# A change to a kernel

A Trainium2 kernel in raw Bass. Each change is traced through the code before it is run; then its result is given, and at the end why.

## The kernel

This version passes the check below. Parts that the changes do not touch are left out, as marked.

~~~python
from contextlib import ExitStack
import concourse.bass as bass
from concourse import mybir
F32 = mybir.dt.float32
F16 = mybir.dt.float16
I32 = mybir.dt.int32
I16 = mybir.dt.int16
U32 = mybir.dt.uint32
ALU = mybir.AluOpType
ACT = mybir.ActivationFunctionType
AX_X = mybir.AxisListType.X
P = 128
EPS = 1e-5
SQUARES = 10
# ... lines 15 to 20 stand in the diff
ALL_ONE = dict(allow_small_or_imprecise_dtypes=True)
class Count:
    def __init__(self):
        self.n = 0
    def up(self, by=1):
        self.n += by
        return self.n
def gnn_moe_kernel(nc, x, x_cols, x_cols_last, src, dst, w_root, w_neigh, b_gnn, rw1, rb1, rw2, rb2,
                   ew1, eb1, ew2, eb2, ew3, eb3, out):
    N, D = x.shape
    E = src.shape[0]
    NE, _, HID = ew1.shape
    RH = rw1.shape[1]
    KD = D // P
    KH = HID // P
# ... lines 36 to 46 left out
    RT = P // R8
    GG = -(-((TH * P + 2 * NB * (R8 - 1)) // R8) // P)
    HI = GG * R8
    UNIT, UNITS = 2, 4
    assert UNIT * UNITS == RT and UNIT == 2
    NT = ((E + NB * (R8 - 1)) // R8 + NB * (UNIT - 1) + RT - UNIT) // RT
    MIX = NB
    PER = (NT - MIX) // MIX
    STEP_ROWS, STEP_COLS = MIX + 1, PER + UNITS
    order = [t for q in range(MIX) for t in (*range(NT - 1 - PER * q, NT - 1 - PER * (q + 1), -1), q)]
# ... lines 57 to 61 left out
    steps = [(g, t, u) for g, t in enumerate(order) for u in (range(UNITS) if t < MIX else (None,))]
    NSTEP = len(steps)
# ... lines 64 to 66 left out
    W1 = D + 2
    W2 = 2 * D
# ... lines 69 to 74 left out
    SLOTS = 24
    RING = (16, 12)
    BT = 13
    BY_BN, XSET = 25, 4
# ... lines 79 to 86 left out
    HR, XS = 1, 3
    YB, YG, XR = 4, 6, 4
    SPREAD = 64
    IN_PASS, PIECE = 10, 8
# ... lines 91 to 93 left out
    with ExitStack() as ctx:
        def sb(name, shape, dt=F32):
            return ctx.enter_context(nc.sbuf_tensor(name, shape, dt))
        def sem(name):
            return ctx.enter_context(nc.semaphore(name))
# ... lines 99 to 147 left out
        rows1 = arena[:, 0:SLOTS * W1].rearrange("p (r w) -> p r w", w=W1)
# ... lines 149 to 156 left out
        ident = sb("ident", [P, P])
        below = sb("below", [P, P])
        ones = sb("ones", [P, P])
# ... lines 160 to 168 left out
        stats = sb("stats", [P, NB, 6])
# ... lines 170 to 190 left out
        banks = ctx.enter_context(nc.psum_tensor("ps", [P, 8 * 512], F32))
        ps = [banks[:, i * 512:(i + 1) * 512] for i in range(8)]
# ... lines 193 to 241 left out
        groups = [range(g, min(g + GROUP, NB)) for g in range(0, NB, GROUP)]
# ... lines 243 to 255 left out
        REC = W12 + KH * D + D
# ... lines 257 to 277 left out
        r1 = carve(KD, RH)
        r2 = carve(NE)
        NBR = 2 * NE * KH + 1
        bias_rows = carve(P)[0:NBR, :]
        row_b2 = carve(NE)[0:1, :]
        wide_b2 = carve(NE)
        bias_cols = carve(NBR)
        br1 = bias_cols[:, 2 * NE * KH:NBR]
# ... lines 286 to 323 left out
        h_again = late[:, 0:HR * GROUP * D].rearrange("p (r b d) -> p r b d", r=HR, b=GROUP)
        row_b3 = late[0:1, GROUP * D + D:GROUP * D + D + NE * D]
        rh = late[:, HR * GROUP * D:HR * GROUP * D + GROUP * P]
        x1 = by_block[:, :, 0:D]
        xn = by_block[:, :, D:W2]
# ... lines 329 to 367 left out
        s_v = sem("vector_step")
# ... lines 369 to 399 left out
        s_row = [sem(f"row_in_{i}") for i in range(max(RING))]
        s_hot = [sem(f"edge_hot_made_{i}") for i in (1, 2)]
        s_sum = [sem(f"tile_summed_{i}") for i in (1, 2)]
        s_add = [sem(f"tile_added_{i}") for i in (1, 2)]
# ... lines 404 to 410 left out
        s_hin = [sem(f"h_again_{i}") for i in range(HR)]
        s_xin = [sem(f"x_again_{i}") for i in range(XS)]
        s_u = sem("half_product")
# ... lines 414 to 416 left out
        s_stat = sem("x1_stats_made")
        s_rw = sem("router_weights_in")
        s_ew = sem("expert_weights_in")
        s_bT = sem("biases_turned")
        s_pad = sem("route_constants_set")
        s_even = sem("half_width_tables_made")
        s_b3 = sem("last_bias_spread_by_pe")
        s_b3a = sem("last_bias_kept")
# ... lines 425 to 431 left out
        s_rha = sem("router_hidden_made")
        s_lg = sem("logits_summed")
        s_lga = sem("logits_made")
# ... lines 435 to 471 left out
        def sp_edges(e):
# ... lines 473 to 502 left out
            e.dma_start(acc[:, NB * W2 - over:NB * W2], local[:, 0:over]).then_inc(s_cleared, 16)
        def sp_x_rows(e, i):
            blocks, at_ = x_sets[i], i % 3 * XSET
# ... lines 506 to 601 left out
        def pe_edges(e):
# ... lines 603 to 650 left out
            e.matmul(ps[7][:, 0:NB2], ones[0:NB2, :], ends_t[0:NB2, :], start=True, stop=True).then_inc(s_unit_sum, 1)
# ... lines 652 to 680 left out
        def pe_centre(e, k):
# ... lines 682 to 685 left out
            out_ = ps[k].rearrange("p (m n) -> p m n", m=2)
# ... lines 687 to 709 left out
        def act_edges(e):
            for i in range(2):
                e.wait_ge(s_bkt_t, i + 1)
                e.activation(bucket_t[0:TC, i * 512:(i + 1) * 512], ps[i][0:TC, :], ACT.Copy).then_inc(s_bkt_c, 1)
# ... lines 714 to 716 left out
            for b in range(NB):
# ... lines 718 to 722 left out
                if not by_pool(b):
# ... lines 724 to 726 left out
                    e.activation(aside[made % 2], bucket_h, ACT.Abs, bias=minus[:, b:b + 1]).then_inc(s_aside, 1)
# ... lines 728 to 730 left out
                    e.activation(mask[b % MR], aside[made % 2], ACT.Relu, bias=ones[:, 0:1], scale=-1.0).then_inc(s_maska, 1)
# ... lines 732 to 748 left out
        def act_stats(e, i):
# ... lines 750 to 752 left out
            for b in blocks:
                row = x_rows[:, x_slot[b], :]
                e.activation(row, row, ACT.Copy, accum_out=stats[:, b, 0:1]).then_inc(s_asum, 1)
            sums = (i - bn_sets) * (XSET + 1) + XSET
            e.wait_ge(s_asum, sums)
            e.activation(mv[:, b0:b0 + n, 0], stats[:, b0:b0 + n, 0], ACT.Copy, scale=-1.0 / D).then_inc(s_asum, 1)
            e.wait_ge(s_asum, sums + 1)
            for b in blocks:
                row = x_rows[:, x_slot[b], :]
                e.activation(row, row, ACT.Square, bias=mv[:, b, 0:1], accum_out=stats[:, b, 1:2]).then_inc(s_asq, 1)
        def act_centred(e):
            e.wait_ge(s_unit_sum, 2)
            for k in range(KD):
                e.activation(both[:, :, k, :], ps[k].rearrange("p (m n) -> p m n", m=2), ACT.Copy).then_inc(s_wca, 1)
        def act_z(e, b):
# ... lines 768 to 772 left out
            e.activation(z_rows[:, b % ZR, :], ps[2 + b % 2][:, 0:D], ACT.Copy, scale=rstd[:, b:b + 1]).then_inc(s_z, 1)
        def z_written(i):
            return s_zout[i % 2], 16 * (i // 2 + 1)
        def act_low(e, c):
# ... lines 777 to 779 left out
            e.activation(lowpart[:, c % 2, :], ps[4 + c % 2][:, HI:2 * HI], ACT.Copy).then_inc(s_lowp, 1)
        def dve_edges(e):
# ... lines 782 to 902 left out
            e.tensor_scalar(ends_t[0:NB2, :], ident[0:NB2, 0:NB2], end_of, None, ALU.mult).then_inc(s_jump, 1)
# ... lines 904 to 906 left out
            for k in range(TW // BT):
# ... lines 908 to 919 left out
                for i, part, u in ((0, high, BY_ACT), (1, low, 0)):
                    e.tensor_tensor(paired(hot_col[:, r, u:BT, i, :]), paired(is_col[:, r, u:BT, :]),
                                    across(part, t0 + u, BT - u, HI), ALU.mult).then_inc(s_hcold, 1)
# ... lines 923 to 936 left out
        def dve_segments(e):
# ... lines 938 to 952 left out
            e.tensor_scalar(seg_i[:, :], seg[:, :], float(NB - 1), float(W2), ALU.min, ALU.mult).then_inc(s_seg, 1)
        def dve_units(e):
# ... lines 955 to 961 left out
            e.tensor_scalar(diag[0:NB2, :], ident[0:NB2, 0:NB2], key[0:NB2, :], None, ALU.mult).then_inc(s_unit, 1)
# ... lines 963 to 975 left out
        def dve_regions(e):
# ... lines 977 to 988 left out
            e.tensor_tensor(is_end[0:NB2, :], ident[0:NB2, NB - 1:NB], ident[0:NB2, NB2 - 1:NB2], ALU.add).then_inc(s_v, 1)
            e.wait_ge(s_v, v.up(5))
            e.tensor_tensor(spare_t[0:NB2, :], spare_t[0:NB2, :], wide(is_end[0:NB2, :]), ALU.mult).then_inc(s_v, 1)
            e.tensor_scalar(to_first, to_first, -float(RT), float(NT * RT), ALU.mult, ALU.add).then_inc(s_v, 1)
# ... lines 993 to 1059 left out
        def sp_list(e, i, a, z):
# ... lines 1061 to 1064 left out
            if z > whole:
                e.dma_start(loaded_tiles[0:rest, i, whole, :], tiles_of[i][whole * P:NT, :]).then_inc(came, 16)
        def dve_rsqrt(e, b0, n, made=s_v):
            var, guess, part = (nsc[:, i, b0:b0 + n] for i in range(3))
# ... lines 1069 to 1072 left out
            for shift_by, factor in ((5.0, 1.0), (0.5625, -0.5 * 0.375 ** 3)):
                e.wait_ge(s_v, v.up())
                e.tensor_tensor(part, guess, guess, ALU.mult).then_inc(s_v, 1)
                e.wait_ge(s_v, v.up())
                e.scalar_tensor_tensor(part, part, factor, var, ALU.mult, ALU.mult).then_inc(s_v, 1)
                if factor == 1.0:
                    e.wait_ge(s_v, v.up())
                    e.scalar_tensor_tensor(part, part, -10.0 / 3.0, part, ALU.add, ALU.mult).then_inc(s_v, 1)
                e.wait_ge(s_v, v.up())
                out_ = guess if factor == 1.0 else rstd[:, b0:b0 + n]
                e.scalar_tensor_tensor(out_, part, shift_by, guess, ALU.add, ALU.mult).then_inc(
# ... lines 1084 to 1086 left out
        def dve_stat(e, b):
            if b % XSET == 0:
                e.wait_ge(*x_rows_in(b // XSET))
            e.bn_stats(stats[:, b, :], x_rows[:, x_slot[b], :]).then_inc(s_bn, 1)
        def dve_variance(e):
            e.wait_ge(s_bn, BY_BN)
            for b in range(BY_BN):
                e.bn_aggr(mv[:, b, :], stats[:, b, :]).then_inc(s_v, 1)
            e.wait_ge(s_v, v.up(BY_BN))
            e.tensor_scalar(nsc[:, 0, 0:BY_BN], mv[:, 0:BY_BN, 1], EPS, None, ALU.add).then_inc(s_var, 1)
        def dve_nodes(e):
# ... lines 1098 to 1104 left out
            e.memset(rows1[:, :, D:W1], 1.0).then_inc(s_one, 1)
# ... lines 1106 to 1111 left out
        def dve_index(e, a, z):
# ... lines 1113 to 1117 left out
            from_, to_ = (0, whole * P) if a else (whole * P, NT)
            e.wait_ge(s_v, v.n)
            if a:
                e.wait_ge(s_region, 12)
                e.tensor_copy(aside_t, ci[:, 0:MIX]).then_inc(s_v, 1)
# ... lines 1123 to 1125 left out
                e.tensor_tensor(ci[:, 0:MIX], ci[:, 0:MIX], aside_t, ALU.add).then_inc(s_v, 1)
# ... lines 1127 to 1131 left out
            v.up()
        STRIDE, ROOT_AT = 6, 4
        def beside(g):
            b, at_ = divmod(g, STRIDE)
# ... lines 1136 to 1142 stand in the diff
            slot = slot_of(k, i)
            earlier_pass = len(range(slot, NT, RING[0])) if i else 0
            return s_row[slot], 16 * (earlier_pass + k // RING[i] + 1)
        def pool_pass(e, i):
# ... lines 1147 to 1154 left out
            for g, t in enumerate(order):
                slot = slot_of(g, i)
                if g >= RING[i]:
                    e.wait_ge(s_sum[i], first[g - RING[i] + 1])
                if i == 0 and t < whole * P and min(order[0:g]) >= whole * P:
                    e.wait_ge(s_idx, 2)
                row = rows2[:, slot, :] if i else rows1[:, slot, 0:D]
                e.indirect_dma_start(out=row, out_offset=None, in_=table,
                                     in_offset=bass.IndirectOffsetOnAxis(ap=idx[:, t:t + 1], axis=0)
                                     ).then_inc(s_row[slot], 16)
# ... lines 1165 to 1168 left out
        def act_pass_1(e):
            e.wait_ge(s_rP, 1)
            e.activation(bias_all, ps[6][:, 0:D], ACT.Copy).then_inc(s_rA, 1)
            for b in range(NB):
                row = pre[:, b % PR, :]
                e.wait_ge(s_pre, b + 1)
                e.activation(row, row, ACT.Relu).then_inc(s_h, 1)
                e.wait_ge(s_h, b + 1)
                e.activation(by_block[:, b, 0:D], row, ACT.Copy, scale=deg[:, b:b + 1]).then_inc(s_half, 1)
        def act_pass_2(e):
            for g in range(NT):
                slot, sq = slot_of(g, 1), RING[1] + g % SQUARES
                e.wait_ge(*landed(g, 1))
                if g >= SQUARES:
                    e.wait_ge(s_sum[1], first[g - SQUARES + 1])
                e.activation(rows2[:, sq, :], rows2[:, slot, :], ACT.Square).then_inc(s_sq, 1)
                if g == SPREAD:
                    act_spread(e)
# ... lines 1187 to 1200 stand in the diff
                    moving = rows2[part, slot:sq + 1:sq - slot, :]
                    out_ = out_.rearrange("p (a w) -> p a w", a=2)
                e.matmul(out_, hot[part, g % HOTS, :], moving, start=True, stop=True).then_inc(s_sum[i], 1)
                if s + 1 == first[g + 1]:
                    if i and g == SPREAD:
                        pe_spread(e)
                    if i:
                        for stage in beside_pe.get(g, ()):
# ... lines 1209 to 1211 left out
        def dve_places(a):
            z = min(NSTEP, a + OFFS)
            _, places = nc.values_load_multi_w_load_instructions(
                offs[0:1, a:z], engines=[mybir.EngineType.DVE], min_val=0, max_val=(NB - 1) * W2,
# ... lines 1216 to 1228 stand in the diff
                    for stage in h_at.get(s, ()):
                        dve_h(e, *stage)
# ... lines 1231 to 1237 stand in the diff
                    g, t, _ = steps[s]
                    if i:
                        e.wait_ge(s_sq, g + 1)
                    else:
                        e.wait_ge(*landed(g, 0))
                    e.tensor_scalar(hot[:, g % HOTS, :], iota[:, :], local[:, t:t + 1], None,
                                    ALU.is_equal).then_inc(s_hot[i], 1)
                if a >= 0:
# ... lines 1246 to 1252 stand in the diff
                e.matmul(ps[6][:, 0:D], ones[0:1, :], bg[:, :], start=True, stop=True).then_inc(s_rP, 1)
            if b >= 2:
                e.wait_ge(s_rA, b)
# ... lines 1256 to 1264 left out
        position = {t: g for g, t in enumerate(order)}
        most_whole = (E + (NB - 1) * (R8 - 1)) // P
        def complete_at(r):
            if r == NB - 1:
                return NT - 1
            whole_tiles = range(NT - (r + 1) * most_whole // (NB - 1), NT)
            return max(position[t] for t in (*whole_tiles, *range(r + 1)))
# ... lines 1272 to 1285 left out
        def dve_h(e, g, stage, r=None):
            b0, z = groups[g][0], groups[g][-1] + 1
            if stage == "degree":
                e.wait_ge(s_add[0], first[complete_at(z - 1) + 1])
                e.tensor_copy(deg[:, b0:z], by_block[:, b0:z, D]).then_inc(s_v, 1)
                v.up()
            elif stage == "divisor":
                e.wait_ge(s_v, v.n)
                e.tensor_scalar(rden[:, b0:z], deg[:, b0:z], 1.0, None, ALU.max).then_inc(s_v, 1)
                e.memset(by_block[:, b0:z, D:W1], 0.0).then_inc(s_v, 1)
# ... lines 1296 to 1301 left out
            else:
                if r == b0:
# ... lines 1304 to 1307 left out
                    if g >= 2:
                        e.wait_ge(s_hout[g % 2], h_written(g - 2))
                        e.wait_ge(s_half, groups[g - 2][-1] + 1)
# ... lines 1311 to 1319 left out
        def sp_block(r):
            return nc.values_load(perm[0:1, r:r + 1], engines=[mybir.EngineType.SP], min_val=0,
                                  max_val=(NB - (1 if r == NB - 1 else 2)) * D,
                                  skip_runtime_bounds_check_because="the last block has the last rank")
# ... lines 1324 to 1330 left out
        def half_of(g):
            return range(-(-len(groups[g]) // 2))
        def pair_of(g, h):
# ... lines 1334 to 1382 stand in the diff
                ticks.setdefault(t, []).append(stage)
            def x1_slowly(pair, t):
                for g in pair:
                    put(t, "x1", g)
                    for h in half_of(g):
# ... lines 1388 to 1393 stand in the diff
                    span_no[g] = len(span_of)
                span_of[pair[0]] = (groups[pair[0]][0], sum(len(groups[g]) for g in pair))
                put(t, "route", pair[0], 0)
                put(t, "route", pair[0], 1)
                t += 1
                for g in pair:
                    for h in half_of(g):
                        put(t, "norm", g, h)
                        put(t + 2, "flip", g, h)
                        t += 1
                    for step in (3, 4, 5):
                        put(t + step - 1, "route", g, step)
                    put(t + 5, "best", g)
                return t + 6
# ... lines 1408 to 1415 stand in the diff
                    put(t + 1, "lanes", s, q)
                    put(t + 2, "places", s, q)
                    t += 2
                put(t + 1, "sort", s, 12)
                return t + 2
            def gates_of(s, t):
                for i, step in enumerate((13, 14, 15)):
                    put(t + i, "sort", s, step)
                return t + 3
            t = gates_of(0, 2)
            t = x1_slowly([IN_PASS + 1], t)
            t = route_slowly([IN_PASS, IN_PASS + 1], t)
            t = x1_slowly([IN_PASS + 2], t)
            t = route_slowly([IN_PASS + 2], t)
            t = sort_slowly(1, t)
            assert t <= tile0[1] - AHEAD, (t, tile0[1])
# ... lines 1432 to 1488 left out
        def sp_records(e):
# ... lines 1490 to 1493 left out
            e.dma_start(bias_rows[0:NE * KH, :], eb1.rearrange("e (k p) -> (e k) p", p=P)).then_inc(s_rw, 16)
            e.dma_start(bias_rows[NE * KH:2 * NE * KH, :], eb2.rearrange("e (k p) -> (e k) p", p=P)).then_inc(s_rw, 16)
            e.dma_start(bias_rows[2 * NE * KH:NBR, :], rb1.rearrange("(a n) -> a n", a=1)).then_inc(s_rw, 16)
            e.dma_start(row_b2, rb2.rearrange("(a n) -> a n", a=1)).then_inc(s_rw, 16)
            e.dma_start(r1, rw1.rearrange("(k p) n -> p k n", p=P)).then_inc(s_rw, 16)
# ... lines 1499 to 1504 left out
            e.wait_ge(s_b3, 1 + NE)
# ... lines 1506 to 1512 left out
        def sp_h_again(e, g):
            b0, n = groups[g][0], len(groups[g])
            if g >= HR:
                e.wait_ge(s_u, g - HR + 1)
            for j in range(n):
                e.dma_start(h_again[:, g % HR, j, :], rows_of(h_table, sp_block(b0 + j))).then_inc(s_hin[g % HR], 16)
        def x_in(g):
            return s_xin[g % XS], 16 * sum(len(groups[k]) for k in range(g % XS, g + 1, XS))
        def h_in(g):
            return s_hin[g % HR], 16 * sum(len(groups[k]) for k in range(g % HR, g + 1, HR))
        def sp_x_again(e, g):
# ... lines 1524 to 1527 left out
            if g < NG - 1:
                for r in groups[g]:
                    e.dma_start(xn[:, r, :], rows_of(x, sp_block(r))).then_inc(s_xin[g % XS], 16)
            else:
                e.wait_ge(s_vv, NG + 1)
                e.dma_start(xn[0:LAST, b0, :], x[b0 * P:N, :]).then_inc(s_xin[g % XS], 16)
# ... lines 1534 to 1551 left out
        def sp_xn(e, g):
            b0, n = groups[g][0], len(groups[g])
            e.wait_ge(s_xn2, b0 + n)
            e.dma_start(xn_table[b0 * P:(b0 + n) * P, :].rearrange("(b p) d -> p b d", p=P),
                        xn[:, b0:b0 + n, :]).then_inc(s_xnout2[g % 2], 16)
# ... lines 1557 to 1559 left out
        def sp_store(e, b0, b1):
            for r in range(b0, b1):
                if r < NB - 1:
                    e.dma_start(rows_of(out, sp_block(r)), x1[:, r, :]).then_inc(s_out, 16)
                else:
                    e.dma_start(out[r * P:N, :], x1[0:LAST, r, :]).then_inc(s_out, 16)
# ... lines 1566 to 1590 left out
        def pool_fetch(e, k):
# ... lines 1592 to 1598 left out
            else:
                e.wait_ge(s_rh, IN_PASS)
# ... lines 1601 to 1617 left out
        def dve_last(e):
            e.wait_ge(s_add[1], NSTEP)
            place_of = {}
            for stage, n, *step in plan:
                dve_stage(e, stage, n, *step)
                if stage == "weights":
# ... lines 1624 to 1627 left out
                    if n == 0:
                        e.wait_ge(s_b3a, 4 + NE)
# ... lines 1630 to 1632 left out
                elif stage == "lift":
                    b, i = dense_tiles[n % DENSE * NE + n // DENSE]
                    e.wait_ge(s_v, v.n)
                    at_ = i * REC + W12 + KH * D
# ... lines 1637 to 1640 left out
                elif stage == "finish" and n >= XT:
# ... lines 1642 to 1646 left out
                    e.scalar_tensor_tensor(x1[:, b, :], ps[3][:, 0:D], dense_gate[:, b - NB + DENSE, i:i + 1],
                                           x1[:, b, :], ALU.mult, ALU.add).then_inc(s_y, 1)
# ... lines 1649 to 1657 left out
                elif stage == "back":
                    e.wait_ge(s_back[n % (YG // 2)], 16 * (n // (YG // 2) + 1))
                    for c in range(2):
                        i = 2 * n + c
                        if i:
                            e.wait_ge(s_acc, i)
                        e.scalar_tensor_tensor(x1[:, n, :], y_in[:, i % YG, :], gate[:, c, n:n + 1], x1[:, n, :],
# ... lines 1665 to 1671 stand in the diff
                dve_route(e, n, step[0])
            elif stage == "best":
                dve_best(e, n)
            elif stage == "sort":
                dve_sort(e, n, step[0])
            elif stage == "tiles":
# ... lines 1678 to 1688 stand in the diff
                e.wait_ge(s_vv, NG)
                e.memset(q_part, 0.0).then_inc(s_vv, 1)
        def dve_x1(e, g):
            b0, n = groups[g][0], len(groups[g])
# ... lines 1693 to 1701 stand in the diff
                if step == 0:
                    e.wait_ge(s_stat, b0 + n)
                    for b in range(b0, b0 + n):
                        e.bn_aggr(mv[:, b, :], stats[:, b, :]).then_inc(s_v, 1)
# ... lines 1706 to 1712 left out
            if step == 5:
                b0, n = groups[g][0], len(groups[g])
                e.wait_ge(s_lg, g + 1)
                if g == 0:
                    e.wait_ge(s_pad, 2)
                    e.wait_ge(s_b3a, 4 + NE)
                e.tensor_tensor(logits[:, b0:b0 + n, 0:NE],
                                ps[6][:, 0:n * TOP_PAD].rearrange("p (i m) -> p i m", m=TOP_PAD)[:, :, 0:NE],
                                wide_b2.unsqueeze(1).to_broadcast([P, n, NE]), ALU.add).then_inc(s_lga, 1)
        def dve_best(e, g):
            b0, n = groups[g][0], len(groups[g])
            e.wait_ge(s_lga, g + 1)
# ... lines 1725 to 1734 left out
        def dve_sort(e, s, step):
# ... lines 1736 to 1744 left out
            prev, own, tiles, upto_t, first_t, off = (ex[:, i, :] for i in range(6))
# ... lines 1746 to 1786 left out
            elif step == 5:
# ... lines 1788 to 1796 left out
                e.tensor_copy(tiles, ex_i).then_inc(s_v, 1)
                e.wait_ge(s_v, v.up())
                e.tensor_tensor_scan(upto_t, tiles, tiles, 0.0, ALU.add, ALU.bypass).then_inc(s_v, 1)
                e.wait_ge(s_v, v.up())
                e.tensor_tensor(first_t, upto_t, tiles, ALU.subtract).then_inc(s_v, 1)
# ... lines 1802 to 1804 left out
            elif step == 6:
                e.tensor_tensor(plc, cum_, tot, ALU.subtract).then_inc(s_v, 1)
                e.wait_ge(s_v, v.up())
                e.tensor_tensor(plc, plc, off.unsqueeze(2).to_broadcast(by_expert), ALU.add).then_inc(s_v, 1)
# ... lines 1809 to 1814 stand in the diff
                for c in range(2):
                    e.tensor_reduce(spot[:, c, 0:n], is_[c].rearrange("p a b -> p b a"), AX_X, ALU.add).then_inc(s_v, 1)
                e.wait_ge(s_v, v.up(2))
            elif step == 7:
# ... lines 1819 to 1821 left out
                e.wait_ge(s_v, v.up())
                e.tensor_copy(lane_of_two[:, :, 0:n, :], parts.unsqueeze(3).to_broadcast([P, 2, n, 2])).then_inc(s_v, 1)
                e.wait_ge(s_v, v.up())
# ... lines 1825 to 1834 stand in the diff
                                ALU.mult).then_inc(s_rec, 1)
            elif step == 12:
                e.wait_ge(s_tokp, piece0[s] + pieces[s])
# ... lines 1838 to 1856 left out
        def dve_tiles(e, s, q):
# ... lines 1858 to 1869 left out
            e.tensor_scalar(lanes, blocks_, lane_no, None, ALU.mult).then_inc(s_v, 1)
# ... lines 1871 to 1882 left out
        def dve_dense_gates(e):
            shape = [P, DENSE, NE]
            for c, out_ in enumerate((dense_gate, dense_part)):
                e.tensor_tensor(out_, iota[:, 0:NE].unsqueeze(1).to_broadcast(shape),
                                chosen[:, c, NB - DENSE:NB].unsqueeze(2).to_broadcast(shape), ALU.is_equal).then_inc(s_v, 1)
            e.wait_ge(s_v, v.up(2))
            for c, out_ in enumerate((dense_gate, dense_part)):
                e.tensor_tensor(out_, out_, gate[:, c, NB - DENSE:NB].unsqueeze(2).to_broadcast(shape),
                                ALU.mult).then_inc(s_v, 1)
            e.wait_ge(s_v, v.up(2))
            e.tensor_tensor(dense_gate, dense_gate, dense_part, ALU.add).then_inc(s_v, 1)
# ... lines 1894 to 1899 stand in the diff
                for b in pair_of(n, step[0]):
                    e.activation(x1[:, b, :], x1[:, b, :], ACT.Tanh, scale=rden[:, b:b + 1]).then_inc(s_tanh, 1)
            elif stage == "norm":
                e.wait_ge(s_shift, span_no[n] + 1)
                for b in pair_of(n, step[0]):
                    e.activation(xn[:, b, :], x1[:, b, :], ACT.Identity, bias=shift[:, b:b + 1],
                                 scale=rstd[:, b:b + 1]).then_inc(s_xn2, 1)
            elif stage == "flip":
                m = len(pair_of(n, step[0]))
                if n and n != IN_PASS:
# ... lines 1910 to 1916 stand in the diff
        def act_last(e):
            for stage, n, *step in plan:
                act_stage(e, stage, n, *step)
                if stage == "sort" and step[0] == 13:
# ... lines 1921 to 1925 left out
                elif stage == "sort" and step[0] == 14:
# ... lines 1927 to 1929 left out
                elif stage == "turn":
# ... lines 1931 to 1933 left out
                    e.activation(xT[:, n % 2, :], ps[0][:, 0:D], ACT.Copy).then_inc(s_moved, 1)
                elif stage == "layer1":
# ... lines 1936 to 1941 left out
                    for m in range(KH):
                        r = e.activation(h1[:, n % 2, m * P:(m + 1) * P], ps[1][:, m * P:(m + 1) * P], ACT.Relu,
                                         bias=weights_of(n, W12 - 2 * KH + m, 1))
                    r.then_inc(s_h1, 1)
                elif stage == "layer2":
# ... lines 1947 to 1949 left out
                    for m in range(KH):
                        r = e.activation(h2[:, n % 2, m * P:(m + 1) * P], ps[2][:, m * P:(m + 1) * P], ACT.Relu,
                                         bias=weights_of(n, W12 - KH + m, 1))
                    r.then_inc(s_h2, 1)
        def act_spread(e):
            e.activation(iota_e[:, :], iota[:, :], ACT.Copy).then_inc(s_even, 1)
            for c in range(2):
# ... lines 1957 to 1970 stand in the diff
        def act_route(e, g, step):
            blocks = groups[g]
            n = len(blocks)
            if step == 3:
# ... lines 1975 to 1981 stand in the diff
            elif stage == "route":
                pe_route(e, n, step[0])
            elif stage == "sums":
                pe_sums(e, n)
            elif stage == "places":
                pe_places(e, n, step[0])
        def pe_last(e):
            e.wait_ge(s_add[1], NSTEP)
            for stage, n, *step in plan:
                pe_stage(e, stage, n, *step)
                if stage == "turn":
# ... lines 1993 to 1995 left out
                    for j in range(KD):
                        m = e.transpose(ps[0][:, j * P:(j + 1) * P], xg[:, n % XR, j * P:(j + 1) * P], ident[:, :])
                    m.then_inc(s_turn, 1)
                elif stage == "layer1":
                    if n < XT:
                        e.wait_ge(s_moved, n + 1)
                        e.wait_ge(s_wcopy, n + 1)
                        moving = xT[:, n % 2, :]
                    else:
                        b = dense_tiles[n - XT][0]
                        e.wait_ge(s_xnM, moves[NG])
                        moving = flipped(b // GROUP)[:, b % GROUP, :, :].rearrange("p k m -> p (k m)")
                    if n:
                        e.wait_ge(s_h1, n)
                    pe_layer(e, n, ps[1], 0, moving).then_inc(s_l1, 1)
# ... lines 2011 to 2015 left out
                elif stage == "layer3":
# ... lines 2017 to 2027 left out
                    for j in range(KH):
                        m = e.matmul(ps[3][:, 0:D], h2[:, n % 2, j * P:(j + 1) * P], last_of[j],
                                     start=(j == 0), stop=(j == KH - 1))
# ... lines 2031 to 2042 stand in the diff
            for m in range(KH):
                for j in range(KD):
                    at_ = left_at + j * HID + m * P
                    t = e.matmul(bank[:, m * P:(m + 1) * P], weights_of(k, at_, P), moving[:, j * P:(j + 1) * P],
                                 start=(j == 0), stop=(j == KD - 1))
            return t
        def pe_flip(e, g, h):
            if (g, h) == (0, 0):
# ... lines 2051 to 2061 stand in the diff
            if step == 3:
                e.wait_ge(s_xnM, moves[g + 1])
# ... lines 2064 to 2070 stand in the diff
                e.wait_ge(s_rha, g + 1)
                if g:
                    e.wait_ge(s_lga, g)
                for i in range(n):
                    at_ = i * TOP_PAD
                    m = e.matmul(ps[6][:, at_:at_ + NE], rh[:, i * P:(i + 1) * P], r2, start=True, stop=True)
                m.then_inc(s_lg, 1)
        def pe_sums(e, s):
# ... lines 2079 to 2083 left out
            e.matmul(ps[7][:, 256:256 + NE * n], ones[:, :], member[:, 0:NE * n], start=True,
# ... lines 2085 to 2092 left out
        block = ctx.enter_context(nc.Block())
# ... lines 2094 to 2130 left out
def kernel(**inputs):
# ... lines 2132 to 2141 left out
    for name in _INS:
        a = np.ascontiguousarray(inputs[name])
        arrays[f"in_{name}"] = a
        args.append(nc.dram_tensor(f"in_{name}", a.shape, mybir.dt.from_np(a.dtype), kind="ExternalInput").ap())
    args.append(nc.dram_tensor("result", arrays["in_x"].shape, F32, kind="ExternalOutput").ap())
# ... lines 2147 to 2149 left out
~~~

## The check

Each version is built for the chip and then run in the instruction-level simulator with its race detector on. The run must end, and the outputs must be finite and agree with the reference within bounds. A version can fail by a data race, a semaphore race, a deadlock, NaN or inf, wrong values, a read of memory that it has not written, or a refusal by the build. The simulator fills memory that was never written with NaN and refuses most reads of bytes that still belong to an earlier tile.

## Change 1, to the kernel above

~~~diff
--- before.py
+++ after.py
@@ -15,6 +15,7 @@
 HOTS = 6
 BANKS = 4
 LAG = 3
+BANKS_2, LAG_2 = 6, 5
 OFFS = 8
 TOP_PAD = 8
 GROUP = 4
@@ -1136,7 +1137,7 @@
             return b if at_ == ROOT_AT and b < NB else None
         kept_at = {first[g + 1] + LAG + 1: beside(g) for g in range(NT) if beside(g) is not None}
         assert max(kept_at) < NSTEP
-        assert RING[1] + SQUARES <= SLOTS and BANKS == LAG + 1 <= HOTS
+        assert RING[1] + SQUARES <= SLOTS and BANKS == LAG + 1 <= HOTS and BANKS_2 == LAG_2 + 1 <= HOTS
         def slot_of(k, i):
             return k % RING[i]
         def landed(k, i):
@@ -1187,14 +1188,14 @@
                 for stage in beside_act.get(g, ()):
                     act_stage(e, *stage)
         def pe_pass(e, i):
-            width = (W1, W2)[i]
+            width, n_banks = (W1, W2)[i], (BANKS, BANKS_2)[i]
             for s, (g, t, u) in enumerate(steps):
                 slot, sq = slot_of(g, i), RING[1] + g % SQUARES
                 part = slice(0, P) if u is None else slice(u * P // UNITS, (u + 1) * P // UNITS)
-                moving, out_ = rows1[part, slot, :], ps[s % BANKS][:, 0:width]
+                moving, out_ = rows1[part, slot, :], ps[s % n_banks][:, 0:width]
                 if u:
-                    if s >= BANKS:
-                        e.wait_ge(s_add[i], s - BANKS + 1)
+                    if s >= n_banks:
+                        e.wait_ge(s_add[i], s - n_banks + 1)
                 else:
                     e.wait_ge(s_hot[i], g + 1)
                 if i:
@@ -1216,13 +1217,13 @@
                 skip_runtime_bounds_check_because="the block's number was limited to NB - 1")
             return dict(zip(range(a, z), places))
         def dve_pass(e, i):
-            width = (W1, W2)[i]
+            width, n_banks, lag = (W1, W2)[i], (BANKS, BANKS_2)[i], (LAG, LAG_2)[i]
             if i:
                 e.wait_ge(s_half, NB)
             else:
                 e.wait_ge(s_offs, 32)
             place = dve_places(0)
-            for s in range(NSTEP + LAG):
+            for s in range(NSTEP + lag):
                 if i == 0 and s in kept_at:
                     dve_root(e, kept_at[s])
                 if i == 0:
@@ -1231,7 +1232,7 @@
                 elif s < NSTEP and not steps[s][2]:
                     for stage in beside_dve.get(steps[s][0], ()):
                         dve_stage(e, *stage)
-                a = s - LAG
+                a = s - lag
                 if a >= 0 and a % OFFS == 0 and a + OFFS < NSTEP:
                     place.update(dve_places(a + OFFS))
                 if s < NSTEP and not steps[s][2]:
@@ -1246,7 +1247,7 @@
                     if a:
                         e.wait_ge(s_add[i], a)
                     block = acc[:, bass.ds(place.pop(a), width)]
-                    e.tensor_tensor(block, ps[a % BANKS][:, 0:width], block, ALU.add)._wait_ge(
+                    e.tensor_tensor(block, ps[a % n_banks][:, 0:width], block, ALU.add)._wait_ge(
                         s_sum[i], a + 1).then_inc(s_add[i], 1)
         def pe_root(e, b):
             if b == 0:
@@ -1334,49 +1335,55 @@
             return groups[g][2 * h:2 * h + 2]
         beside_dve, beside_act, beside_pe = {}, {}, {}
         def plan_second_pass():
+            taken_by_dve = set()
             def put(engine, g, *stage):
-                if g < NT:
-                    engine.setdefault(g, []).append(stage)
+                assert g < NT
+                engine.setdefault(g, []).append(stage)
+                return g
+            def put_dve(g, *stage):
+                while g in taken_by_dve or order[g] < MIX or order[g - 1] < MIX:
+                    g += 1
+                taken_by_dve.add(g)
+                return put(beside_dve, g, *stage)
             for g in range(IN_PASS + 1):
-                t = complete_at(groups[g][-1]) + LAG + 2
-                put(beside_dve, t, "x1", g)
+                t = put_dve(complete_at(groups[g][-1]) + LAG_2 + 2, "x1", g, 0)
+                t = put_dve(t + 1, "x1", g, 1)
                 put(beside_act, t + 13, "tanh", g, 0)
-                put(beside_act, t + 15, "tanh", g, 1)
-                put(beside_dve, t + 18, "x2", g)
-                assert t + 18 < NT
+                put(beside_act, t + 14, "tanh", g, 1)
+                t = put_dve(t + 16, "x2", g)
                 if g == IN_PASS:
+                    for j in range(len(groups[g])):
+                        t = put_dve(t + 1, "stats", g, j)
                     break
                 span_no[g], span_of[g] = g, (groups[g][0], len(groups[g]))
-                put(beside_dve, t + 21, "route", g, 0)
-                put(beside_dve, t + 22, "route", g, 1)
-                put(beside_act, t + 35, "norm", g, 0)
-                put(beside_act, t + 36, "norm", g, 1)
-                put(beside_pe, t + 37, "flip", g, 0)
-                put(beside_act, t + 50, "flip", g, 0)
-                put(beside_pe, t + 51, "flip", g, 1)
-                put(beside_act, t + 64, "flip", g, 1)
-                put(beside_pe, t + 65, "route", g, 3)
-                put(beside_act, t + 78, "route", g, 3)
-                put(beside_pe, t + 79, "route", g, 4)
-                put(beside_dve, t + 86, "route", g, 5)
-                put(beside_dve, t + 87, "best", g)
-                assert t + 87 < NT, (g, t)
+                for j in range(len(groups[g])):
+                    t = put_dve(t + 1, "stats", g, j)
+                t = put_dve(t + 1, "route", g, 0)
+                t = put_dve(t + 1, "route", g, 1)
+                t = put(beside_act, t + 12, "norm", g, 0)
+                t = put(beside_act, t + 1, "norm", g, 1)
+                t = put(beside_pe, t + 1, "flip", g, 0)
+                t = put(beside_act, t + 11, "flip", g, 0)
+                t = put(beside_pe, t + 1, "flip", g, 1)
+                t = put(beside_act, t + 11, "flip", g, 1)
+                t = put(beside_pe, t + 1, "route", g, 3)
+                t = put(beside_act, t + 11, "route", g, 3)
+                t = put(beside_pe, t + 1, "route", g, 4)
+                t = put_dve(t + LAG_2 + 2, "route", g, 5)
+                t = put_dve(t + 1, "best", g)
                 if g == cut[1] - 1:
-                    sorted_at = t + 88
-            t = sorted_at
-            put(beside_dve, t, "sort", 0, 2)
-            put(beside_pe, t + 1, "sums", 0)
-            for i, step in enumerate((4, 5, 6, 7)):
-                put(beside_dve, t + 7 + 2 * i, "sort", 0, step)
-            t += 16
+                    sorted_at = t + 1
+            t = put_dve(sorted_at, "sort", 0, 2)
+            t = put(beside_pe, t + 1, "sums", 0)
+            t += LAG_2 + 1
+            for step in (4, 5, 6, 61, 7, 71):
+                t = put_dve(t + 1, "sort", 0, step)
             assert position[NT - PIECE * CTE] < t and position[NT - PIECE * P // 2] < t
             for q in range(pieces[0]):
-                put(beside_dve, t, "tiles", 0, q)
-                put(beside_dve, t + 1, "lanes", 0, q)
-                put(beside_pe, t + 2, "places", 0, q)
-                t += 7
-            put(beside_dve, t, "sort", 0, 12)
-            assert t < NT
+                t = put_dve(t + 1, "tiles", 0, q)
+                t = put_dve(t + 1, "lanes", 0, q)
+                t = put(beside_pe, t + 1, "places", 0, q) + LAG_2 + 1
+            t = put_dve(t + 1, "sort", 0, 12)
         def side_work():
             ticks = {}
             def put(t, *stage):
@@ -1388,6 +1395,8 @@
                         t += 1
                         put(t, "tanh", g, h)
                     put(t + 2, "x2", g)
+                    for j in range(len(groups[g])):
+                        put(t + 2, "stats", g, j)
                 return t + 3
             def route_slowly(pair, t):
                 for g in pair:
@@ -1408,8 +1417,9 @@
             def sort_slowly(s, t):
                 put(t, "sort", s, 2)
                 put(t + 1, "sums", s)
-                for i, step in enumerate((4, 5, 6, 7)):
-                    put(t + 2 + i, "sort", s, step)
+                for i, steps in enumerate(((4,), (5,), (6, 61), (7, 71))):
+                    for step in steps:
+                        put(t + 2 + i, "sort", s, step)
                 t += 6
                 for q in range(pieces[s]):
                     put(t, "tiles", s, q)
@@ -1665,7 +1675,10 @@
                                                ALU.mult, ALU.add).then_inc(s_acc, 1)
         def dve_stage(e, stage, n, *step):
             if stage == "x1":
-                dve_variation(e, n)
+                for part in step or range(2):
+                    dve_variation(e, n, part)
+            elif stage == "stats":
+                dve_x1_stats(e, n, step[0])
             elif stage == "x2":
                 dve_x1(e, n)
             elif stage == "route":
@@ -1678,11 +1691,13 @@
                 dve_tiles(e, n, step[0])
             elif stage == "lanes":
                 dve_lanes(e, n, step[0])
-        def dve_variation(e, g):
+        def dve_variation(e, g, part):
             b0, n = groups[g][0], len(groups[g])
             s_part, q_part = (by_block[:, b0:b0 + n, i * D:(i + 1) * D] for i in range(2))
-            e.wait_ge(*h_in(g))
-            e.tensor_tensor(s_part, s_part, h_again[:, g % HR, 0:n, :], ALU.mult).then_inc(s_u, 1)
+            if part == 0:
+                e.wait_ge(*h_in(g))
+                e.tensor_tensor(s_part, s_part, h_again[:, g % HR, 0:n, :], ALU.mult).then_inc(s_u, 1)
+                return
             e.wait_ge(s_u, g + 1)
             e.scalar_tensor_tensor(s_part, s_part, -2.0, q_part, ALU.mult, ALU.add).then_inc(s_vv, 1)
             if g == NG - 1:
@@ -1693,9 +1708,10 @@
             e.wait_ge(s_tanh, b0 + n)
             e.wait_ge(*x_in(g))
             e.tensor_tensor(x1[:, b0:b0 + n, :], x1[:, b0:b0 + n, :], xn[:, b0:b0 + n, :], ALU.add).then_inc(s_x1, 1)
+        def dve_x1_stats(e, g, j):
+            b = groups[g][j]
             e.wait_ge(s_x1, g + 1)
-            for b in groups[g]:
-                e.bn_stats(stats[:, b, :], x1[:, b, :]).then_inc(s_stat, 1)
+            e.bn_stats(stats[:, b, :], x1[:, b, :]).then_inc(s_stat, 1)
         def dve_route(e, g, step):
             if g in span_of:
                 b0, n = span_of[g]
@@ -1809,6 +1825,7 @@
                 e.wait_ge(s_v, v.up())
                 e.tensor_tensor(place[:, 0:NE * n], place[:, 0:NE * n], ps[7][:, 0:NE * n], ALU.add).then_inc(s_v, 1)
                 e.wait_ge(s_v, v.up())
+            elif step == 61:
                 for c in range(2):
                     e.tensor_tensor(is_[c], is_[c], plc, ALU.mult).then_inc(s_v, 1)
                 e.wait_ge(s_v, v.up(2))
@@ -1825,10 +1842,12 @@
                 e.tensor_scalar(parts, spots, 7, None, ALU.logical_shift_right).then_inc(s_v, 1)
                 e.wait_ge(s_v, v.up())
                 e.tensor_copy(tile_of_two[:, :, 0:n, :], parts.unsqueeze(3).to_broadcast([P, 2, n, 2])).then_inc(s_v, 1)
+                e.wait_ge(s_v, v.up())
+            elif step == 71:
                 e.tensor_tensor(past[:, 0:nt, :], iota[:, 0:nt].unsqueeze(2).to_broadcast([P, nt, NE - 1]),
                                 upto_t[:, 0:NE - 1].unsqueeze(1).to_broadcast([P, nt, NE - 1]),
                                 ALU.is_ge).then_inc(s_v, 1)
-                e.wait_ge(s_v, v.up(2))
+                e.wait_ge(s_v, v.up())
                 e.tensor_reduce(cumul[:, 0:nt], past[:, 0:nt, :], AX_X, ALU.add).then_inc(s_v, 1)
                 e.wait_ge(s_v, v.up())
                 e.tensor_scalar(rec_at[:, tile0[s]:tile0[s] + nt], cumul[:, 0:nt], float(REC), None,
@@ -1894,6 +1913,8 @@
             e.wait_ge(s_v, v.up())
         def flipped(g):
             return xnT_pass if g < IN_PASS else xnT_last
+        def side_bank(g, after_pass):
+            return ps[6 if g < IN_PASS else after_pass]
         def act_stage(e, stage, n, *step):
             if stage == "tanh":
                 e.wait_ge(s_vv, n + 1)
@@ -1910,7 +1931,7 @@
                     e.wait_ge(s_rh, n)
                 e.wait_ge(s_xnT, moves[n] + step[0] + 1)
                 j = 2 * step[0]
-                e.activation(flipped(n)[:, j:j + m, :, :].rearrange("p b k m -> p (b k m)"), ps[4][:, 0:m * D],
+                e.activation(flipped(n)[:, j:j + m, :, :].rearrange("p b k m -> p (b k m)"), side_bank(n, 4)[:, 0:m * D],
                              ACT.Copy).then_inc(s_xnM, 1)
             elif stage == "route":
                 act_route(e, n, step[0])
@@ -1957,14 +1978,14 @@
                 e.activation(block_two[:, c, :, :], iota[:, 0:NB].unsqueeze(2).to_broadcast([P, NB, 2]),
                              ACT.Copy, bias=float((2 + c) * BLOCKS2)).then_inc(s_even, 1)
             e.wait_ge(s_bT, 1)
-            e.activation(bias_cols, ps[5][:, 0:NBR], ACT.Copy).then_inc(s_b3a, 1)
+            e.activation(bias_cols, ps[6][:, 0:NBR], ACT.Copy).then_inc(s_b3a, 1)
             e.wait_ge(s_b3a, 1)
             for i in range(2):
                 e.activation(records[:, :, W12 - 2 * KH + i * KH:W12 - KH + i * KH],
                              bias_cols[:, i * NE * KH:(i + 1) * NE * KH].rearrange("p (e k) -> p e k", e=NE),
                              ACT.Copy).then_inc(s_b3a, 1)
             e.wait_ge(s_b3, 1)
-            e.activation(wide_b2, ps[4][:, 0:NE], ACT.Copy).then_inc(s_b3a, 1)
+            e.activation(wide_b2, ps[7][:, 0:NE], ACT.Copy).then_inc(s_b3a, 1)
             for i in range(NE):
                 e.wait_ge(s_b3, i + 2)
                 e.activation(records[:, i, W12 + KH * D:REC], ps[6 + i % 2][:, 0:D], ACT.Copy).then_inc(s_b3a, 1)
@@ -1975,7 +1996,7 @@
                 e.wait_ge(s_rh, g + 1)
                 if g:
                     e.wait_ge(s_lg, g)
-                e.activation(rh[:, 0:n * P], ps[5][:, 0:n * P], ACT.Relu, bias=br1).then_inc(s_rha, 1)
+                e.activation(rh[:, 0:n * P], side_bank(g, 5)[:, 0:n * P], ACT.Relu, bias=br1).then_inc(s_rha, 1)
         def pe_stage(e, stage, n, *step):
             if stage == "flip":
                 pe_flip(e, n, step[0])
@@ -2031,12 +2052,11 @@
                     m.then_inc(s_l3, 1)
         def pe_spread(e):
             e.wait_ge(s_rw, 96)
-            e.transpose(ps[5][:, 0:NBR], bias_rows, ident[0:NBR, 0:NBR]).then_inc(s_bT, 1)
-            e.matmul(ps[4][:, 0:NE], ones[0:1, :], row_b2, start=True, stop=True).then_inc(s_b3, 1)
+            e.transpose(ps[6][:, 0:NBR], bias_rows, ident[0:NBR, 0:NBR]).then_inc(s_bT, 1)
+            e.matmul(ps[7][:, 0:NE], ones[0:1, :], row_b2, start=True, stop=True).then_inc(s_b3, 1)
             e.wait_ge(s_ew, N_EW)
             for i in range(NE):
-                if i >= 2:
-                    e.wait_ge(s_b3a, 4 + i - 1)
+                e.wait_ge(s_b3a, 1 if i == 0 else 4 + i - 1)
                 e.matmul(ps[6 + i % 2][:, 0:D], ones[0:1, :], row_b3[:, i * D:(i + 1) * D], start=True,
                          stop=True).then_inc(s_b3, 1)
         def pe_layer(e, k, bank, left_at, moving):
@@ -2051,11 +2071,13 @@
                 e.wait_ge(s_b3a, 4 + NE)
             else:
                 e.wait_ge(s_xnM, moves[g] + h)
+            if 0 < g < IN_PASS and h == 0:
+                e.wait_ge(s_lga, g)
             for i, b in enumerate(pair_of(g, h)):
                 e.wait_ge(s_xn2, b + 1)
                 for k in range(KD):
                     at_ = (i * KD + k) * P
-                    m = e.transpose(ps[4][:, at_:at_ + P], xn[:, b, k * P:(k + 1) * P], ident[:, :])
+                    m = e.transpose(side_bank(g, 4)[:, at_:at_ + P], xn[:, b, k * P:(k + 1) * P], ident[:, :])
             m.then_inc(s_xnT, 1)
         def pe_route(e, g, step):
             n = len(groups[g])
@@ -2064,7 +2086,7 @@
                 if g:
                     e.wait_ge(s_rha, g)
                 for k in range(KD):
-                    m = e.matmul(ps[5][:, 0:n * P], r1[:, k, :], flipped(g)[:, 0:n, k, :], start=(k == 0),
+                    m = e.matmul(side_bank(g, 5)[:, 0:n * P], r1[:, k, :], flipped(g)[:, 0:n, k, :], start=(k == 0),
                                  stop=(k == KD - 1))
                 m.then_inc(s_rh, 1)
             elif step == 4:
~~~

### Trace

1. The hunks in order:
   - Constants BANKS_2, LAG_2 = 6, 5, and an assert against HOTS.
   - `pe_pass` and `dve_pass`: bank count and lag chosen per pass. Pass 2 rotates banks 0 to 5.
   - `plan_second_pass`: new `put_dve`, other ticks, stages "x1" 0/1, "stats", sort 61 and 71.
   - `side_work`: the new stages "stats", sort 61 and 71.
   - `dve_stage`, `dve_variation`, `dve_x1_stats`: x1 work split; semaphores s_u, s_vv, s_x1, s_stat.
   - `dve_sort`: 6 split into 6/61, 7 into 7/71; s_v.
   - `side_bank`: flips and router hidden go to bank 6 for g < 10, else banks 4 and 5.
   - `act_spread` / `pe_spread`: banks 5, 4 become 6, 7, with new s_b3a waits.
   - `pe_flip`: new wait on s_lga.

2. Bank rotation. Step s=6 (u None or 0) writes bank 0 after only `e.wait_ge(s_hot[i], g + 1)`. Is add 0, the reader of bank 0, done? The hot of step s is issued at DVE iteration s. Iteration s-1 ended with add a = s-1-5 = s-6, so at s=6 that is add 0, on the same queue. The Trainium skill (PSUM page) says the VectorE queue is strict FIFO, and the vector page has a DRAIN after each op before the next starts, so the later hot's increment follows the add's PSUM read. For u > 0 the wait is s_add ≥ s-5, which names add s-6 exactly. Middle step s=301: bank 1, add 295. The last step is NSTEP-1, and the loop NSTEP+5 reaches a = NSTEP-1. `BANKS_2 == LAG_2 + 1` keeps this exact.

3. Hot slots. HOTS = 6, so the hot for g overwrites that of g-6. Add s-6 waited for s_sum ≥ s-5. The steps of g-6 end at first[g-5]-1, and five tiles lie between, so this is ≤ s-6. Every read of the old slot is covered, with no room to spare.

4. Banks 4 and 5 at the start of pass 2. Earlier users are the setup stages and pass 1's root products (`pe_root`, `dve_root`). DVE waits `s_half, NB` before any pass-2 hot, and PE waits on the hot, so ACT's and DVE's earlier work is behind it. In pass 2 bank users are: 0-5 sums, 6 spread and side work, 7 spread and sums/places.

5. Are block sums complete when x1 reads them? x1 stands at t ≥ c+7, with c = complete_at. At iteration first[t]-1 DVE waited s_add ≥ first[t]-6, so adds 0 to first[t]-7 are complete. The last step of tile c is first[c+1]-1, and first[c+7] ≥ first[c+1]+6, hence it is ≤ first[t]-7. The bound meets exactly.

6. Spread on banks 6 and 7.
   - PE writes the transpose to bank 6 (s_bT=1), then row_b2 to bank 7 (s_b3=1).
   - i=0 writes bank 6 after s_b3a ≥ 1, which is ACT's bias_cols copy out of bank 6.
   - i=1 needs 4 (copy 1, records 2 and 3, wide_b2 4), so bank 7 has been read.
   - i=2 needs 5, the first record copy from bank 6; i=3 needs 6.
   - ACT's waits on PE are s_bT 1, s_b3 1, then i+2. None depends on a later PE item, so no cycle. Pass-1 readers of 6 and 7 are behind s_half.

7. Bank 6 in a group's chain. flip(0,0) waits 4+NE, all spread reads. flip(g,1) waits s_xnM ≥ moves[g]+1, so ACT has copied half 0. Route 3 waits moves[g+1], both halves out. Route 4 waits s_rha g+1, so the hidden values left bank 6. The logits there are read by DVE route 5 (s_lga), and flip(g+1,0) now waits s_lga ≥ g+1. Every hand-over has its wait. For accumulation, route 3 runs k=0 with start and k=1 without over the same columns, with no other group open in bank 6.

8. Group 10 in `pe_last`: flips use bank 4 and hidden uses bank 5. `e.wait_ge(s_add[1], NSTEP)` precedes, so the last sums were read. Its logits in bank 6 wait s_lga 10.

9. Can the new wait in flip hang PE? From x1 at t0: tanh t0+14 and t0+15, x2 t0+17, stats to +21, route to +23, norm +35/+36, flip PE +37, route 4 PE +73, route 5 DVE +80, plus skips. The next group's flip is at spacing+37. The needed spacing is about 43 plus skips, less the five or so tiles DVE can run past a blocked PE. The old schedule required `t + 87 < NT` at group 9, with about 9 of some 50 blocks left, which implies NT around 500 or more and a spacing above roughly 41. The true NT depends on E, and on NB and R8, which are in lines left out. A full pass of larger size gives a wide margin; at the bound it is narrow.

10. DVE waiting for PE: route 5 at g_p+7, where PE needs only hots ≤ g_p and adds already issued. ACT stages wait for PE or DVE stages at lower ticks; ACT has delivered the squares those need. PE stages wait for ACT stages 11 ticks back in plan. ACT runs ahead by at most 10 squares, so at PE's tick g ACT can reach its stages ≤ g. No cycle.

11. Split stages. Part 0 returns after s_u; part 1 waits `s_u, g + 1`, so the in-place product is visible. `step or range(2)` runs both in the last phase. Each stats stage waits s_x1 g+1, and s_stat still rises once per block in order, so route 0's `b0 + n` holds. ACT and PE ignore "stats", as they ignore "x2" in the printed branches.

12. Sort split. Step 6 closes place with v.up(); 61 then does is_, up(2), the reduction, up(2). Step 7 had two increments and up(2); now up() stands after tile_of_two and up() after past. Totals agree. `is_` and `plc` are used in step 6 without a definition in its printed body, so they come from the function's head. `nt` and any scratch aliasing under interleaved stages stand in left-out lines.

13. Build asserts: `assert g < NT` now covers every side stage. The sort takes about 13 plus nine or ten per piece against 16 plus seven. Whether it fits depends on left-out sizes; no printed line shows it overrunning.

14. Weighing: the riskiest new access is the reuse of bank 6 by flip(g+1) after the logits, closed by `e.wait_ge(s_lga, g)`. Rotation, hots and block sums meet their bounds exactly. What remains is the planner's fit into NT and unseen scratch aliasing. No printed line fails, so the forecast is a pass.

Verdict before the run: it passes the check (chance of passing: 77 in 100).

### Result

The version passed the check. It also gave the right result on a Trainium2 chip.

## Why change 1 passed

A near version deadlocked:

~~~text
DeadlockException: Deadlock detected!
simulate(): machine quiescent with 6 timeline(s) still parked — deadlock:
  Core 0: PE waits for DVE, DVE waits for PE.
  Core 0: PE is stuck at I-9177 (EventSemaphore, just before kernel.py:2078): logits_made (Sem223) is 10 and must be >= 11. DVE I-34980 (TensorTensor, kernel.py:1735) would add 1, but comes 12 instructions after I-34942, where DVE is stuck; 2 more instructions would add to it.
[cut]
~~~

From that version to this one:

~~~diff
--- before.py
+++ after.py
@@ -1914,4 +1914,6 @@
         def flipped(g):
             return xnT_pass if g < IN_PASS else xnT_last
+        def side_bank(g, after_pass):
+            return ps[6 if g < IN_PASS else after_pass]
         def act_stage(e, stage, n, *step):
             if stage == "tanh":
@@ -1930,5 +1932,5 @@
                 e.wait_ge(s_xnT, moves[n] + step[0] + 1)
                 j = 2 * step[0]
-                e.activation(flipped(n)[:, j:j + m, :, :].rearrange("p b k m -> p (b k m)"), ps[6][:, 0:m * D],
+                e.activation(flipped(n)[:, j:j + m, :, :].rearrange("p b k m -> p (b k m)"), side_bank(n, 4)[:, 0:m * D],
                              ACT.Copy).then_inc(s_xnM, 1)
             elif stage == "route":
@@ -1995,5 +1997,5 @@
                 if g:
                     e.wait_ge(s_lg, g)
-                e.activation(rh[:, 0:n * P], ps[6][:, 0:n * P], ACT.Relu, bias=br1).then_inc(s_rha, 1)
+                e.activation(rh[:, 0:n * P], side_bank(g, 5)[:, 0:n * P], ACT.Relu, bias=br1).then_inc(s_rha, 1)
         def pe_stage(e, stage, n, *step):
             if stage == "flip":
@@ -2070,5 +2072,5 @@
             else:
                 e.wait_ge(s_xnM, moves[g] + h)
-            if g and h == 0:
+            if 0 < g < IN_PASS and h == 0:
                 e.wait_ge(s_lga, g)
             for i, b in enumerate(pair_of(g, h)):
@@ -2076,5 +2078,5 @@
                 for k in range(KD):
                     at_ = (i * KD + k) * P
-                    m = e.transpose(ps[6][:, at_:at_ + P], xn[:, b, k * P:(k + 1) * P], ident[:, :])
+                    m = e.transpose(side_bank(g, 4)[:, at_:at_ + P], xn[:, b, k * P:(k + 1) * P], ident[:, :])
             m.then_inc(s_xnT, 1)
         def pe_route(e, g, step):
@@ -2085,5 +2087,5 @@
                     e.wait_ge(s_rha, g)
                 for k in range(KD):
-                    m = e.matmul(ps[6][:, 0:n * P], r1[:, k, :], flipped(g)[:, 0:n, k, :], start=(k == 0),
+                    m = e.matmul(side_bank(g, 5)[:, 0:n * P], r1[:, k, :], flipped(g)[:, 0:n, k, :], start=(k == 0),
                                  stop=(k == KD - 1))
                 m.then_inc(s_rh, 1)
~~~

The easiest break is the hand-over of side-work PSUM banks at group 11, after the pass. `route_slowly([IN_PASS, IN_PASS + 1], t)` overlaps the pair. If group 10 starts at tick t, its flips stand at t+2 and t+3, and its route 3, 4 and 5 at t+4, t+5 and t+6. Group 11's first flip stands at t+4, ahead of group 10's route 4.

The near version kept all flips and hidden values in `ps[6]`, beside the logits, so `if g and h == 0:` made flip(11,0) wait for `s_lga` ≥ 11. That increment is DVE's route 5 of group 10. It first waits for `s_lg` ≥ 11, which PE gives only in route 4, queued behind the blocked flip.

The message shows PE at `logits_made (Sem223) is 10 and must be >= 11`. DVE is parked 12 instructions before the TensorTensor. The message says that DVE waits for PE; its printed part does not name the semaphore, which is likely another PE result.

Here `if 0 < g < IN_PASS and h == 0:` drops the wait. It can go because `side_bank(g, 4)` and `side_bank(g, 5)` keep the flips and hidden values of groups from 10 on out of bank 6; only their logits still go there, in route 4. `s_xnM` and `s_rha` still order banks 4 and 5. The rule comes from the code: a wait must not need an increment that depends on later work of the same queue.

The trace in hindsight. The forecast was right. Steps 7 and 8 carried it: the `s_lga` hand-over in bank 6, and banks 4 and 5 after the pass. Step 8 stopped at group 10 and never traced group 11's flip against route 4, the order the near version died on.

Step 10, "PE stages wait for ACT stages 11 ticks back", is false: each such PE stage stands 1 or 2 ticks after the newest ACT stage it waits for, while ACT's flip and route stages stand 11 ticks after PE's.

Step 2, "a DRAIN after each op before the next starts", overstates it: the Trainium skill (VectorE page) adds that a next op that is not held starts earlier.

Step 9's NT near 500 was an estimate. Steps 12 and 13 rested on left-out lines; the pass settles their fit for this input.

To carry over. When side work is moved into one shared PSUM bank and gains a wait for the last reader, check in every schedule, the overlapped one after the main pass included, that the awaited increment needs nothing queued later on the waiting engine.
